# A change to a kernel

A Trainium2 kernel in raw Bass. Each change is traced through the code before it is run; then its result is given, and at the end why.

## The inputs

The reference program's inputs, by name, type and shape:

~~~text
x: float32 [3125, 128]
src: int32 [103125]
dst: int32 [103125]
edge_attr_10: float32 [103125, 10]
edge_attr_4: float32 [103125, 4]
edge_weight: float32 [103125]
node_vec1: float32 [3125, 1]
L0_gnn_W_neigh1: float32 [128, 128]
L0_gnn_b_neigh1: float32 [128]
L0_gnn_W_self1: float32 [128, 128]
L0_gnn_b_self1: float32 [128]
L0_gnn_W_neigh2: float32 [128, 128]
L0_gnn_b_neigh2: float32 [128]
L0_gnn_W_self2: float32 [128, 128]
L0_gnn_b_self2: float32 [128]
L1_gnn_W1: float32 [128, 128]
L1_gnn_b1: float32 [128]
L1_gnn_W2: float32 [128, 64]
L1_gnn_b2: float32 [64]
L1_gnn_W3: float32 [64, 128]
L1_gnn_b3: float32 [128]
L1_gnn_W4: float32 [128, 128]
L1_gnn_b4: float32 [128]
L2_gnn_W_fc1: float32 [10, 100]
L2_gnn_W_fc2: float32 [100, 128]
L2_gnn_W_sc0: float32 [32, 32]
L2_gnn_W_sc1: float32 [32, 32]
L2_gnn_W_l1_0: float32 [32, 32]
L2_gnn_W_l1_1: float32 [32, 32]
L2_gnn_W_l2_0: float32 [64, 32]
L2_gnn_W_l2_1: float32 [64, 32]
L2_gnn_W_alpha: float32 [64, 1]
L3_gnn_ip_w1: float32 [128, 256]
L3_gnn_ip_b1: float32 [256]
L3_gnn_ip_ln_w: float32 [256]
L3_gnn_ip_ln_b: float32 [256]
L3_gnn_ip_w2: float32 [256, 128]
L3_gnn_ip_b2: float32 [128]
L3_gnn_pn_w: float32 [128]
L3_gnn_pn_b: float32 [128]
L3_gnn_ta_w1: float32 [1, 128]
L3_gnn_ta_b1: float32 [128]
L3_gnn_ta_ln_w: float32 [128]
L3_gnn_ta_ln_b: float32 [128]
L3_gnn_ta_w2: float32 [128, 128]
L3_gnn_ta_b2: float32 [128]
L3_gnn_g1_w: float32 [128, 128]
L3_gnn_g1_att_src: float32 [4, 32]
L3_gnn_g1_att_dst: float32 [4, 32]
L3_gnn_g1_ew: float32 [128, 128]
L3_gnn_g1_att_edge: float32 [4, 32]
L3_gnn_g1_b: float32 [128]
L3_gnn_g2_w: float32 [128, 128]
L3_gnn_g2_att_src: float32 [4, 32]
L3_gnn_g2_att_dst: float32 [4, 32]
L3_gnn_g2_ew: float32 [128, 128]
L3_gnn_g2_att_edge: float32 [4, 32]
L3_gnn_g2_b: float32 [128]
L3_gnn_n1_w: float32 [128]
L3_gnn_n1_b: float32 [128]
L3_gnn_n2_w: float32 [128]
L3_gnn_n2_b: float32 [128]
~~~

## The kernel

This version passes the check below. Parts that the changes do not touch are left out, as marked.

~~~python
from contextlib import ExitStack
import numpy as np
import concourse.bass as bass
from concourse import mybir
F32 = mybir.dt.float32
I32 = mybir.dt.int32
BF16 = mybir.dt.bfloat16
F16 = mybir.dt.float16
F8 = mybir.dt.float8e4
U8 = mybir.dt.uint8
ALU = mybir.AluOpType
ACT = mybir.ActivationFunctionType
AX = mybir.AxisListType.X
P = 128
N = 3125
E = 103125
D = 128
MUL = 32
HEADS = 4
C = D // HEADS
BUCKETS = -(-N // P)
NP = BUCKETS * P
TILES = -(-E // P)
EP = TILES * P
RUN = TILES
ITEMS = TILES + BUCKETS - 1
RING = 16
TURNS = -(-ITEMS // RING)
ITEMS_RUN = TURNS * RING
IBLK = -(-ITEMS_RUN // P)
IPAD = IBLK * P
ZR = 13
# ... lines 33 to 41 stand in the diff
CHUNKS = [(c, min(c + 512, NP)) for c in range(0, NP, 512)]
SLOT = 3232
MID = NP // 2
GROUP = 4
QUADS = RING // GROUP
# ... lines 47 to 67 left out
def gnn_kernel(nc, io, out):
    with ExitStack() as ctx:
        def sb(name, shape, dt=F32):
            return ctx.enter_context(nc.sbuf_tensor(name, shape, dt))
        sems = {}
        def S(name):
            if name not in sems:
                sems[name] = ctx.enter_context(nc.semaphore(name))
            return sems[name]
        def dram(name, shape, dt=F32):
            return nc.dram_tensor(name, shape, dt).ap()
        ps = ctx.enter_context(nc.psum_tensor("ps", [P, 8 * 512], F32))
# ... lines 80 to 93 left out
        mem = sb("mem", [P, 7 * SLOT + 20 * RUN])
        big = mem[:, 0:7 * SLOT]
        G = [big[:, i * SLOT:i * SLOT + NP] for i in range(7)]
        edge = mem[:, 7 * SLOT:7 * SLOT + 20 * RUN]
        fillw = edge[:, 0:8 * RUN]
# ... lines 99 to 101 left out
        srcI = sb("srcI", [P, IPAD], I32)
        src_scan = sb("src_scan", [P, RUN], I32)
        keep = sb("keep", [P, RUN])
        still = sb("still", [P, RUN])
        bk_row = sb("bk_row", [1, ITEMS_RUN], I32)
        quad_row = sb("quad_row", [1, ITEMS_RUN // GROUP], I32)
# ... lines 108 to 114 stand in the diff
        nodeid, cnt, rowptr, nextptr, deg, invdeg, has, dinv = (nd(i) for i in range(8))
        a8, aeloop8 = nd(8, 8), nd(16, 8)
        nodei = sb("nodei", [P, 3 * BUCKETS], I32)
# ... lines 118 to 120 left out
        am = gat[:, 16 * BUCKETS:24 * BUCKETS]
# ... lines 122 to 132 left out
        carry_in = sb("carry_in", [P, 8])
        rp_d = dram("rp_d", [NP + P])
# ... lines 135 to 146 stand in the diff
            return a.rearrange("p (a b) -> p a b", b=k)
        deg_bc, xT, attr_bc = G[0], G[1], G[5]
        tile_row = G[2][0:1, 0:IPAD].bitcast(I32)
# ... lines 150 to 173 left out
        ae_ring = G[2][:, IPAD + 4 * TW_COLS:IPAD + 4 * TW_COLS + RING * 8]
        taln_kept, taln = G[5][:, CSPLIT:CSPLIT + D], G[3][:, 4 * TW_COLS:4 * TW_COLS + D]
        tw1_ps, tw2_ps = ps[:, 2 * 512:3 * 512], ps[:, 3 * 512:4 * 512]
        run = big[:, 5 * SLOT:5 * SLOT + 4 * RUN]
        pen_keep = big[:, 6 * SLOT:6 * SLOT + RUN]
        pen_still = big[:, 6 * SLOT + RUN:6 * SLOT + 2 * RUN]
        prob_rows = big[:, 5 * SLOT:5 * SLOT + IBLK * 512]
        ea_ring = big[:, 6 * SLOT:6 * SLOT + RING * P]
        sums, scT = edge[:, 0:2 * NP], edge[:, 2 * NP:3 * NP]
        sums_from_1 = mem[:, 7 * SLOT - 256:7 * SLOT + 2 * NP]
        alphaT, convT = edge[:, 0:NP], edge[:, NP:2 * NP]
        sh_rows = edge[:, 0:IBLK * 512]
        shT = edge[:, 3 * NP:3 * NP + 4 * IPAD]
        after = 3 * NP + 4 * IPAD
# ... lines 188 to 194 left out
        pT = edge[:, 0:4 * IPAD]
        zhot = big[:, SLOT:SLOT + ZR * P].bitcast(BF16)
        zhotT = big[:, SLOT + ZR * P:SLOT + 2 * ZR * P].bitcast(BF16)
        zwork = big[:, SLOT + 2 * ZR * P:3 * SLOT]
        zprod, zmask = zwork[:, 0:ZR * 4 * BUCKETS], zwork[:, 1300:1300 + ZR * BUCKETS]
# ... lines 200 to 207 stand in the diff
        t_time, t_var, t_one = (G[6][:, i * ITEMS_RUN:(i + 1) * ITEMS_RUN] for i in range(3))
        LOADS = 6
        HALF = RING // 2
        INV, INV2 = float(1 / np.sqrt(MUL)), float(1 / np.sqrt(2 * MUL))
# ... lines 212 to 218 stand in the diff
                        part(i, i * 2 + (s - lag), (s - lag) % 2)
                    elif not first:
                        part(i - 1, i * 2 + (s - lag), (s - lag) % 2)
# ... lines 222 to 235 stand in the diff
            return n + 1 if n < 2 else 2 + len(CHUNKS) * (n - 1)
# ... lines 237 to 242 left out
        def group_step(i, g, parts, first=False):
            for part, lag in parts:
                if g >= lag:
# ... lines 246 to 251 stand in the diff
        def alt_flag(eng):
            eng.wait_ge(S("flag"), 1)
            return eng.value_load(flag[0:1, 0:1], min_val=0, max_val=1)
# ... lines 255 to 257 left out
        def _(sp):
            def load(dst, src, sem="loads"):
                sp.dma_start(dst, src).then_inc(S(sem), 16)
            load(big[:, 0:RUN].bitcast(I32), io["dst_ext"][0:EP].rearrange("(p j) -> p j", p=P), "scan_loads")
            load(big[:, RUN:2 * RUN].bitcast(I32), io["dst_ext"][1:EP + 1].rearrange("(p j) -> p j", p=P), "scan_loads")
# ... lines 263 to 269 stand in the diff
            load(t_time, io["ew_jp"].rearrange("(p j) -> p j", p=P), "ew_in")
            load(edgew[:, 0:2 * D], io["edgew"], "ew_in")
            load(edgew[:, 2 * D:4 * D], io["att_edge"].to_broadcast([P, 2 * D]), "ew_in")
# ... lines 273 to 276 left out
            sp.dma_start(rp_d[0:NP].rearrange("(b p) -> p b", p=P), rowptr).then_inc(S("node_out"), 16)
            sp.dma_start(rp_d[NP:NP + P].rearrange("(p b) -> p b", p=P), small[:, 0:1]).then_inc(S("node_out"), 16)
# ... lines 279 to 283 left out
            for r in range(2):
                sp.dma_start(item_d[r].rearrange("(c p) -> p c", p=P),
                             item_i[:, r * IBLK:(r + 1) * IBLK]).then_inc(S("node_out"), 16)
# ... lines 287 to 296 left out
            def store_table(i):
                sp.wait_ge(S("table_rows"), i)
                sp.dma_start(tabs[i - 1].rearrange("(b p) f -> p b f", p=P),
                             G[4].rearrange("p (b f) -> p b f", f=D)).then_inc(S("table_out"), 16)
            def alt_table(n):
                sp.wait_ge(S("y"), pass_done(n))
                sp.dma_start(alt_tab.rearrange("(b p) f -> p b f", p=P),
                             G[2].rearrange("p (b f) -> p b f", f=D)).then_inc(S("alt_table_out"), 16)
# ... lines 305 to 320 left out
            sp.sem_inc(S("ae_out"), 16)
            sp.wait_ge(S("tw_out"), 48)
            sp.wait_ge(S("scaled"), 1)
            def edge_turn(i):
                for g in range(QUADS):
                    sp.wait_ge(S("tw1"), i * QUADS + (g + 1))
# ... lines 327 to 333 stand in the diff
                        for j in range(GROUP):
                            features(g * GROUP + j, io["ea10T"][:, bass.ds(first * P + j * P, P)])
                    with sp.Else():
                        hold(sp, S("hid_ps"), i * QUADS + (g + 1))
                        for j in range(GROUP):
                            t = sp.value_load(tile_row[0:1, bass.ds(i * RING + g * GROUP + j, 1)], min_val=0,
                                              max_val=TILES - 1)
# ... lines 341 to 346 left out
            with sp.Fori(1, TURNS) as i:
                edge_turn(i)
                store_terms(i - 1, i * QUADS + 3)
            store_terms(TURNS - 1, STEPS + 3)
# ... lines 351 to 378 stand in the diff
                             G[4][:, a:b].rearrange("p (b f) -> p b f", f=D)).then_inc(S("out_done"), 16)
            sp.wait_ge(S("out_done"), 16 * len(CHUNKS))
        @block.gpsimd
        def _(pool):
# ... lines 383 to 390 left out
            def gather(dst, table, index, sem):
                pool.indirect_dma_start(dst, None, table, bass.IndirectOffsetOnAxis(index, 0)).then_inc(S(sem), 16)
# ... lines 393 to 400 left out
            def gather_pass(n, table, pre=""):
                with pool.Fori(0, TURNS) as i:
                    for u in range(RING):
                        if u % HALF == 0:
                            hold(pool, S(pre + "idx_ready"), i * 2 + (2 * n * TURNS + u // HALF + 1))
                        gather(rows[:, u * P:(u + 1) * P], table, idx_ring[:, u:u + 1], f"{pre}row_in{u // GROUP}")
            def node_gather(dst, table, sem, width):
                for b in range(BUCKETS):
                    gather(dst[:, b * width:(b + 1) * width], table, end_i[:, b:b + 1], sem)
# ... lines 410 to 415 left out
            for c in range(IBLK):
# ... lines 417 to 448 stand in the diff
                for a, b in CHUNKS:
                    for k, (wt, x) in enumerate(pairs):
                        last = pe.matmul(ps[:, a:b], wt, x[:, a:b], start=(k == 0), stop=(k == len(pairs) - 1))
                last.then_inc(S(sem), 1)
            def turn(x, sem):
                for b in range(BUCKETS):
                    last = pe.transpose(ps[:, b * P:(b + 1) * P], x[:, b * P:(b + 1) * P], ident)
                last.then_inc(S(sem), 1)
            def item_turn(x, sem):
                for c in range(IBLK):
                    xc = x[:, c * 512:(c + 1) * 512].rearrange("p (e h) -> p h e", h=4)
                    for h in range(4):
                        k = 4 * c + h
                        last = pe.transpose(ps[:, k * P:(k + 1) * P], xc[:, h, :], ident)
                last.then_inc(S(sem), 1)
            def norm(xs, n):
                avg = ones[:, 0:P] if len(xs) == 1 else ones[:, P:2 * P]
                for part, sem in ((0, "norm_mean"), (1, "norm_var")):
                    for c, (a, b) in enumerate(CHUNKS):
# ... lines 468 to 472 left out
                        last.then_inc(S(sem), 1)
# ... lines 474 to 483 left out
            def gather_pass(n):
                clear()
                with pe.Fori(0, TURNS) as i:
                    for u in range(RING):
                        b = pe.value_load(bk_row[0:1, bass.ds(i * RING + u, 1)], min_val=0, max_val=BUCKETS - 1)
                        if u % GROUP == 0:
                            pe.wait_ge(S(f"alt_row_in{u // GROUP}"), i * (16 * GROUP) + 16 * GROUP * (n * TURNS + 1))
                        pe.wait_ge(S("alt_item_ready"), i * RING + (n * ITEMS_RUN + u + 1))
                        pe.matmul(ps[:, bass.ds(b * P, P)], rows[:, u * P:(u + 1) * P], hot[:, u * P:(u + 1) * P],
                                  start=False, stop=False, skip_group_check=True).then_inc(S("alt_item_done"), 1)
            def weighted_pass(m):
                clear()
                with pe.Fori(0, TURNS) as i:
                    for g in range(QUADS):
                        one_bucket = pe.value_load(quad_row[0:1, bass.ds(i * QUADS + g, 1)], min_val=0, max_val=BUCKETS)
# ... lines 499 to 511 left out
            def count_edges():
# ... lines 513 to 515 left out
                with pe.Fori(0, TURNS) as i:
                    for u in range(RING):
                        c = u % CRING
                        if c == 0:
                            _, buckets = nc.values_load_multi_w_load_instructions(
                                bk_row[0:1, bass.ds(i * RING + u, CRING)], engines=(mybir.EngineType.PE,), min_val=0,
                                max_val=BUCKETS - 1)
# ... lines 523 to 564 left out
            pe.sem_inc(S("item_done"), RING)
# ... lines 566 to 643 left out
            pe.wait_ge(S("scaled"), 2)
# ... lines 645 to 654 stand in the diff
            def edge_w(i, k, g):
# ... lines 656 to 662 left out
            def by_dest(i, k, g):
                one_bucket = pe.value_load(quad_row[0:1, bass.ds(k, 1)], min_val=0, max_val=BUCKETS)
# ... lines 665 to 678 left out
            def tw_first(i, k, g, begin=False):
                pe.wait_ge(S(f"tw_in{g % 2}"), i * (16 * QUADS // 2) + 16 * (g // 2 + 1))
# ... lines 681 to 706 left out
            parts = [(hidden, 0), (lambda i, k, g: tw_first(i, k, g, True), 0), (edge_w, 1), (tw_second, 1), (by_dest, 3),
# ... lines 708 to 746 left out
            def find_sources(g):
                before = ZLOOK * g
                if g == 0:
                    pe.sem_inc(S("zhot_ps"), 2)
                    pe.sem_inc(S("z_ps"), 2)
# ... lines 752 to 763 left out
            for g in range(2):
# ... lines 765 to 772 left out
                pe.wait_ge(S("a8"), g + 1)
                pe.wait_ge(S("table_rows"), 2 + g)
# ... lines 775 to 778 left out
                small_turn(3 + 3 * g, 8)
# ... lines 780 to 787 stand in the diff
                pe.wait_ge(S("norm_in"), 5 + g)
# ... lines 789 to 797 left out
        def _(act):
# ... lines 799 to 806 left out
                    nc.scalar.activation(xs[0][1][:, a:b], ps[:, a:b], ACT.Sqrt, bias=eps[:]).then_inc(S("norm_std"), 1)
# ... lines 808 to 814 stand in the diff
            act.wait_ge(S("deg"), 1)
            nc.scalar.activation(dinv, deg, ACT.Sqrt, bias=1.0).then_inc(S("sqrt_deg"), 1)
            act.sem_inc(S("count_zeroed"), 1)
# ... lines 818 to 834 left out
            for b in range(BUCKETS):
# ... lines 836 to 838 left out
                else:
                    act.wait_ge(S("count_done"), ITEMS_RUN + CRING)
# ... lines 841 to 899 left out
            def copy_w(i, k, g):
                hold(act, S("w_ps"), k + 3)
                hold(act, S("msg"), k + 1)
                for j in range(GROUP):
                    src = ps[:, 512 + j * P:512 + (j + 1) * P]
                    dst = w_ring[:, ((g % 2) * GROUP + j) * P:((g % 2) * GROUP + j + 1) * P]
# ... lines 906 to 915 left out
            act.sem_inc(S("w_copied"), 2)
            act.sem_inc(S("tw_tanh"), 1)
            parts = [(silu, 0), (copy_w, 1), (tanh, 1)]
# ... lines 919 to 931 left out
            for g in range(2):
# ... lines 933 to 935 left out
                if g == 0:
                    act.sem_inc(S("zhotT"), 2)
                def copy_hot(i, k, s):
                    act.wait_ge(S("zhot_ps"), k + (ZLOOK * g + 3))
# ... lines 940 to 954 stand in the diff
        @block.vector
        def _(dve):
            vec = nc.vector
            count = [0]
            def link(ins):
                count[0] += 1
                ins.then_inc(S("dve_link"), 1)
                dve.wait_ge(S("dve_link"), count[0])
# ... lines 963 to 970 left out
            dve.wait_ge(S("scan_loads"), 48)
# ... lines 972 to 975 left out
            vec.tensor_copy(small[:, 32:40], still[:, RUN - 1:RUN].to_broadcast([P, 8])).then_inc(S("keep_last"), 1)
# ... lines 977 to 1047 left out
            vec.tensor_tensor(cut(G[3][:, 0:IPAD], P), cut(G[3][:, 0:IPAD], P), wide(item_off, P),
                              ALU.subtract).then_inc(S("item_f32"), 1)
            dve.wait_ge(S("item_f32"), 1)
            dve.sem_inc(S("slots_free"), 1)
# ... lines 1052 to 1054 left out
            vec.tensor_copy(srcI[:], ps[:, 1024:1024 + IPAD]).then_inc(S("itemsT_used"), 1)
# ... lines 1056 to 1065 left out
            with dve.Fori(0, TURNS) as i:
                for u in range(RING):
                    c = u % CRING
                    dve.wait_ge(S("count_done"), i * RING + (u + 1))
# ... lines 1070 to 1078 left out
            vec.scalar_tensor_tensor(misfit, high_sum, float(OVER_WEIGHT), all_sum, ALU.mult,
                                     ALU.subtract).then_inc(S("over"), 1)
# ... lines 1081 to 1090 stand in the diff
            link(vec.tensor_copy(buckets_f, bk_row[:]))
            link(vec.tensor_tensor(same, first_b, last_b, ALU.is_equal))
# ... lines 1093 to 1103 left out
            def indices(i, u, pre=""):
                vec.tensor_copy(idx_ring[:, u:u + HALF],
                                srcI[:, bass.ds(i * RING + u, HALF)]).then_inc(S(pre + "idx_ready"), 1)
# ... lines 1107 to 1109 left out
            def passed(m):
                dve.wait_ge(S("item_done"), RING + (m + 1) * ITEMS_RUN)
            def sum_rows(n):
# ... lines 1113 to 1120 left out
                with dve.Else():
                    dve.wait_ge(S("high_part"), pass_done(n))
                    if n in NARROW:
                        vec.tensor_tensor(rest_narrow, cut(G[2], P)[:, :, 0:H2], high_narrow,
                                          ALU.subtract).then_inc(S("rest"), 1)
                        dve.wait_ge(S("middle_part"), n + 1)
                        vec.tensor_tensor(low_narrow, rest_narrow, middle_narrow, ALU.subtract).then_inc(S("low_part"), 1)
                    else:
                        vec.tensor_tensor(rest, G[2], parts16[0], ALU.subtract).then_inc(S("rest"), 1)
                        dve.wait_ge(S("middle_part"), n + 1)
                        vec.tensor_tensor(parts16[2], rest, parts16[1], ALU.subtract).then_inc(S("low_part"), 1)
            def group_heads(k, g):
                return vec.tensor_tensor(cut(hot[:, g * GROUP * P:(g + 1) * GROUP * P], P),
                                         iota[:].unsqueeze(1).to_broadcast([P, GROUP, P]),
                                         wide(dloc[:, bass.ds(k * GROUP, GROUP)], P), ALU.is_equal)
            def weighted_pass(n, m):
# ... lines 1137 to 1147 stand in the diff
                for g in range(QUADS):
                    group_step(0, g, parts, first=True)
# ... lines 1150 to 1206 left out
            dve.sem_inc(S("layer_done"), 1)
            dve.sem_inc(S("conv_in"), 1)
            dve.wait_ge(S("nodevec_in"), 64)
            vec.memset(ea_ring, 0.0)
            vec.memset(tw_ring, 0.0)
            dve.wait_ge(S("lin"), 3)
# ... lines 1213 to 1220 stand in the diff
                y0, y1 = row[:, :, 0:MUL], row[:, :, MUL:P].rearrange("p j (c u) -> p j c u", u=MUL)
                wt = cut(w_ring[:, (g % 2) * 512:(g % 2 + 1) * 512], P)
# ... lines 1223 to 1233 left out
                dve.wait_ge(S(f"row_in{g}"), i * (16 * GROUP) + 16 * GROUP)
# ... lines 1235 to 1249 left out
            def add_up(i, k, g):
                one_bucket = dve.value_load(quad_row[0:1, bass.ds(k, 1)], min_val=0, max_val=BUCKETS)
                with dve.If(one_bucket > 0):
                    dve.wait_ge(S("sums_ps"), k + 3)
                    dve.wait_ge(S("summed"), k * GROUP + 2 * GROUP)
                    dst, o = sums_from_1[:, bass.ds(one_bucket * 256, 256)], sums_at(g, 0)
                    vec.tensor_tensor(dst, dst, ps[:, o:o + 256], ALU.add).then_inc(S("summed"), GROUP)
                with dve.Else():
                    dve.wait_ge(S("sums_ps"), k + 3)
                    for j in range(GROUP):
                        b = dve.value_load(bk_row[0:1, bass.ds(k * GROUP + j, 1)], min_val=0, max_val=BUCKETS - 1)
                        dst, o = sums[:, bass.ds(b * 256, 256)], sums_at(g, j)
# ... lines 1262 to 1281 left out
            parts = [(tw_copy, 3), (tw_relu, 0), (messages, 2), (add_up, 4), (heads, 0)]
# ... lines 1283 to 1289 left out
            dve.wait_ge(S("summed"), ITEMS_RUN + 2 * GROUP)
            dve.sem_inc(S("sums"), 1)
            dve.wait_ge(S("sumsT"), 1)
            dve.wait_ge(S("ae_out"), 16 * (TURNS + 1))
# ... lines 1294 to 1304 left out
            dve.sem_inc(S("layer_done"), 1)
            scans = [0]
            def across(dst, k, penal, op0, op1, init):
# ... lines 1308 to 1310 left out
                vec.tensor_copy(small[:, 32:32 + k], dst[:, RUN - 1, 0:k]).then_inc(S("scan_last"), 1)
# ... lines 1312 to 1316 left out
                for h in range(k):
                    last = vec.scalar_tensor_tensor(dst[:, :, h], pen_still if penal else still[:],
# ... lines 1319 to 1325 stand in the diff
                link(last)
                across(fill_v, 8, False, ALU.mult, ALU.add, 0.0).then_inc(S("run8"), 1)
            def zhots(i, k, s, g):
                dve.wait_ge(S("zhot_ps"), k + (ZLOOK * g + 1))
                for j in range(ZR):
                    last = vec.tensor_scalar(zhot[:, (s * ZR + j) * P:(s * ZR + j + 1) * P], iota16,
                                             src_low[:, bass.ds(k * ZR + j, 1)], None, ALU.is_equal)
                last.then_inc(S("zhot"), 1)
            def select(i, k, s, g):
                n = k + ZLOOK * g
                vec.tensor_tensor(cut(zmask, BUCKETS), iota[:, 0:BUCKETS].unsqueeze(1).to_broadcast([P, ZR, BUCKETS]),
                                  wide(src_high[:, bass.ds(k * ZR, ZR)], BUCKETS),
                                  ALU.is_equal).then_inc(S("zmask"), 1)
                dve.wait_ge(S("z_ps"), n + 3)
                dve.wait_ge(S("zmask"), n + 1)
                for a in range(0, ZR, 5):
                    b = min(a + 5, ZR)
                    last = vec.tensor_tensor(cut(zprod[:, a * 100:b * 100], 4), cut(z_candidates(a, b), 4),
                                             wide(zmask[:, a * BUCKETS:b * BUCKETS], 4), ALU.mult)
                last.then_inc(S("z_masked"), 1)
                dve.wait_ge(S("z_masked"), n + 2)
                dve.wait_ge(S("z_taken"), n + 1)
                vec.tensor_reduce(cut(zsum, 4), zprod.rearrange("p (j s h) -> p j h s", j=ZR, h=4), AX,
# ... lines 1349 to 1368 stand in the diff
                link(vec.tensor_copy(cut(parts[0], 4), asrc))
                link(vec.tensor_tensor(rest_v, asrc, cut(parts[0], 4), ALU.subtract))
# ... lines 1371 to 1373 left out
                link(vec.tensor_copy(iota16, iota[:]))
# ... lines 1375 to 1389 stand in the diff
            vec.tensor_scalar(G[1], G[1], v["lnwb"], v["lnbb"], ALU.mult, ALU.add).then_inc(S("ip_norm"), 1)
# ... lines 1391 to 1396 left out
            for g in range(2):
                a8v, loop8 = cut(a8, 8), cut(aeloop8, 8)
                asrc, adst, aloop = a8v[:, :, 0:4], a8v[:, :, 4:8], loop8[:, :, 4 * g:4 * g + 4]
                dve.wait_ge(S("a8_ps"), g + 1)
                vec.tensor_copy(a8, side[:, 0:8 * BUCKETS]).then_inc(S("a8"), 1)
                dve.wait_ge(S("a8"), g + 1)
                find_sources(g, asrc)
# ... lines 1404 to 1409 stand in the diff
                for h in range(4):
                    last = vec.tensor_tensor_scan(run_v[:, :, h], pen_keep, z_v[:, :, h], -BIG, ALU.add, ALU.max)
                link(last)
                across(run_v, 4, True, ALU.add, ALU.max, -BIG).then_inc(S("runmax"), 1)
                zm, pl, sg, amv = cut(zmax, 4), cut(ploop, 4), cut(sseg, 4), cut(am, 8)
# ... lines 1415 to 1423 left out
                link(vec.tensor_tensor(zm, zm, pl, ALU.max))
                link(vec.tensor_tensor(zm, zm, adst, ALU.add))
# ... lines 1426 to 1435 stand in the diff
                link(across(fill_v, 8, False, ALU.mult, ALU.add, 0.0))
# ... lines 1437 to 1440 left out
                dve.wait_ge(S("prob"), g + 1)
                dve.wait_ge(S("runmax_out"), 16 * (g + 1))
                for h in range(4):
# ... lines 1444 to 1451 stand in the diff
                link(vec.tensor_tensor(sg, sg, wide(has, 4), ALU.mult))
                link(vec.tensor_tensor(sg, sg, pl, ALU.add))
# ... lines 1454 to 1466 left out
                if g == 0:
                    vec.tensor_scalar(G[0], G[0], 1.0, None, ALU.subtract).then_inc(S("gat_in"), 1)
                    dve.wait_ge(S("gat_in"), 2)
            vec.scalar_tensor_tensor(G[0], G[0], 1.0, G[3], ALU.subtract, ALU.add).then_inc(S("norm_in"), 1)
            norm([(G[0], G[2])], 8, "layer_done")
def layouts(x):
    def pad(a, *shape):
        out = np.zeros(shape, a.dtype)
        out[tuple(slice(0, n) for n in a.shape)] = a
        return out
    dst = np.full(EP + 1, NP, np.int32)
    dst[0] = -1
    dst[1:E + 1] = x["dst"]
    src = pad(x["src"], EP)
# ... lines 1481 to 1493 left out
    for c in range(3):
        at, to = (wl2a, 2 * MUL + MUL * c) if c < 2 else (wl2b, 0)
# ... lines 1496 to 1523 left out
    for g in range(2):
        for j, name in enumerate(("src", "dst")):
            for h in range(HEADS):
                att[h * C:(h + 1) * C, 8 * g + 4 * j + h] = x[f"L3_gnn_g{g + 1}_att_{name}"][h]
# ... lines 1528 to 1534 stand in the diff
        "attr": pad(x["node_vec1"], NP, 1).T,
# ... lines 1536 to 1543 left out
def kernel(**inputs):
# ... lines 1545 to 1548 left out
    io = {k: nc.dram_tensor(f"in_{k}", a.shape, mybir.dt.from_np(a.dtype), kind="ExternalInput").ap()
# ... lines 1550 to 1554 left out
~~~

## The check

Each version is built for the chip and then run in the instruction-level simulator with its race detector on. The run must end, and the outputs must be finite and agree with the reference within bounds. A version can fail by a data race, a semaphore race, a deadlock, NaN or inf, wrong values, a read of memory that it has not written, or a refusal by the build. The simulator fills memory that was never written with NaN and refuses most reads of bytes that still belong to an earlier tile.

## Change 1, to the kernel above

~~~diff
--- before.py
+++ after.py
@@ -33,9 +33,15 @@
 ZTURNS = RUN // ZR
 assert ZTURNS * ZR == RUN
 ZLOOK = 42
-ZSIDE = ZLOOK // 2 - 1
-ZHALF = ((0, 7), (7, ZR))
-assert ZLOOK + ZSIDE == ZTURNS
+ZCOLS = ZLOOK * ZR
+ZTILES = TILES - ZCOLS
+ZQUADS = ZTILES // 4
+assert ZQUADS * 4 == ZTILES
+TQUADS = -(-TILES // 4)
+FRONT = 32
+RW = D + HEADS
+ZMAX_AT = (316, 292)
+SEG_AFTER, PROB_AFTER, SSEG_AFTER = 8, 60, 60
 BIG = 1e30
 FAR = float(1 << 20)
 LN_EPS = 1e-5
@@ -108,7 +114,7 @@
         rings = sb("rings", [P, 2 * RING * P])
         rows = rings[:, 0:RING * P]
         hot = rings[:, RING * P:2 * RING * P]
-        idx_ring = sb("idx_ring", [P, 2 * ZR], I32)
+        idx_ring = sb("idx_ring", [P, RING], I32)
         node = sb("node", [P, 24 * BUCKETS])
         def nd(i, k=1):
             return node[:, i * BUCKETS:(i + k) * BUCKETS]
@@ -135,12 +141,13 @@
         item_d = dram("item_d", [2, IPAD], I32)
         alt_tab = dram("alt_tab", [NP, D])
         nodevec_d = dram("nodevec_d", [2, NP])
-        tabs = [dram(f"tab{i}", [NP, D]) for i in range(3)]
+        tabs = [dram(f"tab{i}", [NP, RW if i else D]) for i in range(3)]
+        rows_d = dram("rows_d", [P, (FRONT + ITEMS_RUN + GROUP) * D])
+        z_d = dram("z_d", [EP, 4])
         seg_d = dram("seg_d", [EP, 8])
         run8_d = dram("run8_d", [EP, 8])
         run4_d = [dram(f"run4_{i}", [EP, 4]) for i in range(4)]
         p_d = [dram(f"p_{i}", [EP, 4]) for i in range(2)]
-        asrc_d = dram("asrc", [NP, 4])
         tw_d = dram("tw_d", [3, EW])
         ae_d = dram("ae_d", [EW, 8])
         def cut(a, k):
@@ -200,8 +207,14 @@
         zsum, zrest = zwork[:, 1632:1632 + 4 * ZR], zwork[:, 1700:1800]
         ztab = zwork[:, 1800:1950].bitcast(BF16)
         ident16, iota16 = zwork[:, 1952:2016].bitcast(BF16), zwork[:, 2016:2080].bitcast(F16)
-        src_low, src_high = G[6][:, 0:RUN], G[6][:, RUN:2 * RUN]
-        zring = rows[:, 0:2 * ZR * 4]
+        src_low, src_high = G[6][:, 0:ZCOLS], G[6][:, RUN:RUN + ZCOLS]
+        src_look = src_scan[:, 0:ZCOLS]
+        src_tiles = srcI[:, 0:TQUADS * 4]
+        tile_at = 6 * SLOT + 2 * RUN
+        tile_ring = [mem[:, a:a + GROUP * RW].rearrange("p (t f) -> p t f", f=RW)
+                     for a in (tile_at, tile_at + GROUP * RW, tile_at + 2 * GROUP * RW, 3 * SLOT - GROUP * RW)]
+        assert tile_at + 3 * GROUP * RW <= 7 * SLOT
+        assert SLOT + 2 * ZR * P + 2080 <= 3 * SLOT - GROUP * RW
         edgew = G[6][:, 3 * ITEMS_RUN:3 * ITEMS_RUN + 4 * D]
         z_v, run_v = (a.rearrange("p (j h) -> p j h", h=4) for a in (z, run))
         fill_v, ae_v = (a.rearrange("p (j h) -> p j h", h=8) for a in (fillw, ae))
@@ -212,7 +225,7 @@
         zhot_ps = [ps[:, s * 1024:s * 1024 + ZR * P // 2].bitcast(BF16) for s in range(2)]
         def z_candidates(a, b):
             return ps[:, (4 + a // 5) * 512 + (a % 5) * 100:(4 + a // 5) * 512 + (a % 5 + b - a) * 100]
-        def z_steps(eng, parts, most, gathered=lambda i, s, take, give: None):
+        def z_steps(eng, parts, most):
             def step(i, s, parts, first=False):
                 for part, lag in parts:
                     if s >= lag:
@@ -222,14 +235,9 @@
             last = ZLOOK // 2 - 1
             for s in range(2):
                 step(0, s, parts, first=True)
-                gathered(0, s, False, True)
-            with eng.Fori(1, last) as i:
+            with eng.Fori(1, last + 1) as i:
                 for s in range(2):
                     step(i, s, parts)
-                    gathered(i, s, True, True)
-            for s in range(2):
-                step(last, s, parts)
-                gathered(last, s, True, False)
             for s in range(most):
                 step(last + 1, s, [x for x in parts if x[1] > s])
         def pass_done(n):
@@ -246,6 +254,10 @@
                     part(i, i * QUADS + (g - lag), g - lag)
                 elif not first:
                     part(i - 1, i * QUADS + (g - lag), g - lag + QUADS)
+        def tiles_in(g, slot, q):
+            return GROUP * 16 * (TURNS + g * ((TQUADS - slot + 3) // 4) + q // 4 + 1)
+        def tiles_out(g, slot, n):
+            return 16 * (1 + g * ((TQUADS - slot + 3) // 4) + n)
         def hold(eng, sem, val):
             eng.wait_ge(sem, val)
             eng.sem_inc(S("holds"), 1)
@@ -263,7 +275,7 @@
             load(big[:, 2 * RUN:3 * RUN].bitcast(I32), io["dst_first"].unsqueeze(0).to_broadcast([P, TILES]), "scan_loads")
             load(W[:], io["weights"])
             load(V[:], io["vectors"])
-            load(src_scan[:], io["src_rows"].rearrange("t e -> (t e)").rearrange("(p j) -> p j", p=P))
+            load(src_look, io["src_rows"].rearrange("t e -> (t e)")[ZTILES * P:EP].rearrange("(p j) -> p j", p=P))
             load(wfc1[:], io["wfc1"])
             load(att[:], io["att"])
             load(small[:, 16:20], io["ta_cols"])
@@ -327,7 +339,7 @@
                     sp.dma_start(tw_ring[0:3, g % 2 * TW_COLS:(g % 2 + 1) * TW_COLS],
                                  tw_d[:, bass.ds(i * (QUADS * TW_COLS) + g * TW_COLS, TW_COLS)]).then_inc(S(f"tw_in{g % 2}"), 16)
                     def features(u, columns):
-                        sp.dma_start(ea_ring[0:10, u * P:(u + 1) * P], columns).then_inc(S(f"ea_in{g}"), 16)
+                        sp.dma_start(ea_ring[0:10, u * P:(u + 1) * P], columns).then_inc(S(f"load_in{g}"), 16)
                     first = sp.value_load(quad_tile[0:1, bass.ds(i * QUADS + g, 1)], min_val=0, max_val=TILES)
                     with sp.If(first > 0):
                         hold(sp, S("hid_ps"), i * QUADS + (g + 1))
@@ -351,28 +363,43 @@
             sp.wait_ge(S("ae_out"), 16 * (TURNS + 1))
             sp.wait_ge(S("layer_done"), 3)
             load(ae, ae_d[0:EP].rearrange("(p j) h -> p (j h)", p=P), "ae_in")
+            load(src_tiles, io["src_tiles"], "scan_loads")
             def store_gat(g):
                 sp.wait_ge(S("a8"), g + 1)
-                sp.dma_start(asrc_d.rearrange("(b p) h -> p b h", p=P),
-                             a8.rearrange("p (b h) -> p b h", h=8)[:, :, 0:4]).then_inc(S("asrc_out"), 16)
-                store_table(2 + g)
-            store_gat(0)
-            sp.wait_ge(S("fill_zero"), 1)
-            sp.dma_start(seg_d.rearrange("(p j) h -> p (j h)", p=P), fillw).then_inc(S("seg_zeroed"), 16)
-            sp.wait_ge(S("run8"), 1)
-            sp.dma_start(run8_d.rearrange("(p j) h -> p (j h)", p=P), fillw).then_inc(S("run8_out"), 16)
+                sp.dma_start(tabs[1 + g].rearrange("(b p) f -> p b f", p=P)[:, :, D:RW],
+                             a8.rearrange("p (b h) -> p b h", h=8)[:, :, 0:4]).then_inc(S("table_out"), 16)
+                sp.wait_ge(S("table_rows"), 2 + g)
+                sp.dma_start(tabs[1 + g].rearrange("(b p) f -> p b f", p=P)[:, :, 0:D],
+                             G[4].rearrange("p (b f) -> p b f", f=D)).then_inc(S("table_out"), 16)
+            def spill(slot, q):
+                sp.dma_start(rows_d[:, bass.ds(q * (GROUP * D) + FRONT * D, GROUP * D)].rearrange("p (t f) -> p t f", f=D),
+                             tile_ring[slot][:, :, 0:D]).then_inc(S(f"tile_out{slot}"), 16)
+            def spill_terms(slot, q):
+                sp.dma_start(z_d[bass.ds(q * (GROUP * P), GROUP * P), :].rearrange("(t e) h -> e t h", e=P),
+                             tile_ring[slot][:, :, D:RW]).then_inc(S(f"terms_out{slot}"), 16)
+            for slot in range(4):
+                sp.sem_inc(S(f"tile_out{slot}"), 16)
             for g in range(2):
-                if g:
-                    store_gat(1)
-                sp.wait_ge(S("runmax"), g + 1)
-                sp.dma_start(run4_d[2 * g].rearrange("(p j) h -> p (j h)", p=P), run).then_inc(S("runmax_out"), 16)
-                sp.wait_ge(S("seg_out"), 16 * BUCKETS * (g + 1))
-                sp.wait_ge(S("run8_out"), 16)
-                load(fillw, seg_d.rearrange("(p j) h -> p (j h)", p=P), "seg_in")
-                sp.wait_ge(S("prob"), g + 1)
-                sp.dma_start(p_d[g].rearrange("(p j) h -> p (j h)", p=P), z).then_inc(S("p_out"), 16)
-                sp.wait_ge(S("runsum"), g + 1)
-                sp.dma_start(run4_d[2 * g + 1].rearrange("(p j) h -> p (j h)", p=P), run).then_inc(S("runsum_out"), 16)
+                store_gat(g)
+                with sp.Fori(0, ZQUADS // 4) as i:
+                    for slot in range(4):
+                        hold(sp, S(f"row_in{slot}"), i * (GROUP * 16) + tiles_in(g, slot, slot))
+                        spill_terms(slot, i * 4 + slot)
+                        spill(slot, i * 4 + slot)
+                for q in range(ZQUADS // 4 * 4, ZQUADS):
+                    sp.wait_ge(S(f"row_in{q % 4}"), tiles_in(g, q % 4, q))
+                    spill_terms(q % 4, q)
+                    spill(q % 4, q)
+                for q in range(ZQUADS, -(-ZQUADS // 4) * 4):
+                    sp.wait_ge(S(f"row_in{q % 4}"), tiles_in(g, q % 4, q))
+                    spill(q % 4, q)
+                with sp.Fori(-(-ZQUADS // 4), TQUADS // 4) as i:
+                    for slot in range(4):
+                        hold(sp, S(f"row_in{slot}"), i * (GROUP * 16) + tiles_in(g, slot, slot))
+                        spill(slot, i * 4 + slot)
+                for q in range(TQUADS // 4 * 4, TQUADS):
+                    sp.wait_ge(S(f"row_in{q % 4}"), tiles_in(g, q % 4, q))
+                    spill(q % 4, q)
             for c, (a, b) in enumerate(CHUNKS):
                 sp.wait_ge(S("out_rows"), c + 1)
                 sp.dma_start(out[a:b].rearrange("(b p) f -> p b f", p=P),
@@ -417,32 +444,45 @@
                 gather(sh_rows[:, c * 512:(c + 1) * 512], io["ea4_rows"], item_i[:, IBLK + c:IBLK + c + 1], "sh_rows")
             pool.wait_ge(S("table_out"), 16)
             gather_pass(0, tabs[0])
+            def terms_out(g, slot, q):
+                return 16 * (g * ((ZQUADS - slot + 3) // 4) + q // 4 + 1)
+            def gather_tiles(g, a, b):
+                for t in range(a, b):
+                    slot, q = t // GROUP % 4, t // GROUP
+                    if t % GROUP == 0 and (q >= 4 or g):
+                        pool.wait_ge(S(f"tile_out{slot}"), tiles_out(g, slot, q // 4))
+                        if q >= 4:
+                            pool.wait_ge(S(f"terms_out{slot}"), terms_out(g, slot, min(q - 4, (ZQUADS - 1 - slot) // 4 * 4)))
+                    gather(tile_ring[slot][:, t % GROUP, :], tabs[1 + g], src_tiles[:, t:t + 1], f"row_in{slot}")
+            pool.wait_ge(S("scan_loads"), 64)
             for g in range(2):
-                pool.wait_ge(S("asrc_out"), 16 * (g + 1))
-                with pool.Fori(0, ZSIDE) as i:
-                    for s, (a, b) in enumerate(ZHALF):
-                        hold(pool, S("zidx_ready"), i * 2 + (2 * ZSIDE * g + s + 1))
-                        for u in range(a, b):
-                            gather(zring[:, u * 4:(u + 1) * 4], asrc_d, idx_ring[:, u:u + 1], f"z_in{s}")
+                pool.wait_ge(S("table_out"), 16 + 32 * (g + 1))
+                at = ZMAX_AT[g]
+                gather_tiles(g, 0, at)
                 if g == 0:
                     pool.wait_ge(S("run8_out"), 16)
                     node_gather(aeloop8, run8_d, "aeloop_rows", 8)
                 pool.wait_ge(S("runmax_out"), 16 * (g + 1))
                 node_gather(zmax, run4_d[2 * g], "zmax_rows", 4)
-                pool.wait_ge(S("am"), g + 1)
+                gather_tiles(g, at, at + SEG_AFTER)
+                at += SEG_AFTER
+                pool.wait_ge(S("am"), 2 * g + 1)
                 pool.wait_ge(S("seg_zeroed"), 16)
                 for b in range(BUCKETS):
                     pool.indirect_dma_start(
                         seg_d, bass.IndirectOffsetOnAxis(start_i[:, b:b + 1], 0), am[:, b * 8:(b + 1) * 8], None,
                         bounds_check=EP - 1, oob_is_err=False).then_inc(S("seg_out"), 16)
+                gather_tiles(g, at, at + PROB_AFTER)
+                at += PROB_AFTER
                 pool.wait_ge(S("p_out"), 16 * (g + 1))
-                pool.wait_ge(S("runsum_out"), 16 * (g + 1))
                 for c in range(IBLK):
                     gather(prob_rows[:, c * 512:(c + 1) * 512], p_d[g].rearrange("(t e) h -> t (e h)", e=P),
                            item_i[:, IBLK + c:IBLK + c + 1], "prob_rows")
+                gather_tiles(g, at, at + SSEG_AFTER)
+                at += SSEG_AFTER
+                pool.wait_ge(S("runsum_out"), 16 * (g + 1))
                 node_gather(sseg, run4_d[2 * g + 1], "sseg_rows", 4)
-                pool.wait_ge(S("table_out"), 16 * (2 + g))
-                gather_pass(1 + g, tabs[1 + g])
+                gather_tiles(g, at, TQUADS * GROUP)
         @block.tensor
         def _(pe):
             def dense(pairs, sem):
@@ -645,10 +685,10 @@
             turn(G[2], "rowsT")
             pe.wait_ge(S("table_rows"), 1)
             pe.wait_ge(S("sh_rows"), 16 * IBLK)
-            item_turn(sh_rows, "shT_ps")
-            pe.wait_ge(S("shT"), 1)
+            item_turn(sh_rows, "columns_ps")
+            pe.wait_ge(S("columns"), 1)
             def hidden(i, k, g):
-                pe.wait_ge(S(f"ea_in{g}"), i * (16 * GROUP) + 16 * GROUP)
+                pe.wait_ge(S(f"load_in{g}"), i * (16 * GROUP) + 16 * GROUP)
                 pe.wait_ge(S("silu"), k + 2)
                 pe.matmul(ps[0:100, 0:512], wfc1[:],
                           ea_ring[:, g * GROUP * P:(g + 1) * GROUP * P], start=True, stop=True).then_inc(S("hid_ps"), 1)
@@ -780,8 +820,8 @@
                 small_turn(4 + 3 * g, 4)
                 pe.wait_ge(S("prob_rows"), 16 * IBLK * (g + 1))
                 pe.wait_ge(S("table_rows"), 2 + g)
-                item_turn(prob_rows, "pT_ps")
-                pe.wait_ge(S("pT"), g + 1)
+                item_turn(prob_rows, "columns_ps")
+                pe.wait_ge(S("columns"), g + 2)
                 weighted_pass(g)
                 pe.wait_ge(S("gat_rows"), g + 1)
                 turn(G[2], "gatT")
@@ -808,7 +848,7 @@
             def rows_out(n):
                 act.wait_ge(S("rowsT"), n)
                 if n > 1:
-                    act.wait_ge(S("table_out"), 16 * (n - 1))
+                    act.wait_ge(S("table_out"), 16 + 32 * (n - 2))
                 nc.scalar.copy(G[4], acc).then_inc(S("table_rows"), 1)
             act.wait_ge(S("tw_prep"), 4)
             nc.scalar.activation(t_var, t_var, ACT.Sqrt, bias=eps[:]).then_inc(S("tw_std"), 1)
@@ -940,15 +980,62 @@
                     act.wait_ge(S("z_ps"), k + (ZLOOK * g + 1))
                     nc.scalar.copy(zhotT[:, s * ZR * P:(s + 1) * ZR * P], zhot_ps[s]).then_inc(S("zhotT"), 1)
                 z_steps(act, [(copy_hot, 0)], 0)
-                act.wait_ge(S("lp"), g + 1)
+                act.wait_ge(S("z_taken"), ZLOOK * (g + 1) + 1)
+                act.dma_start(z_d[ZTILES * P:EP].rearrange("(p j) h -> p (j h)", p=P),
+                              z[:, 0:ZCOLS * 4]).then_inc(S("z_out"), 16)
+                if g == 0:
+                    act.wait_ge(S("run8"), 1)
+                    act.dma_start(seg_d.rearrange("(p j) h -> p (j h)", p=P), fillw).then_inc(S("seg_zeroed"), 16)
+                act.wait_ge(S("z_out"), 16 * (g + 1))
+                for slot in range(4):
+                    act.wait_ge(S(f"terms_out{slot}"), 16 * (g + 1) * ((ZQUADS - slot + 3) // 4))
+                act.dma_start(z, z_d.rearrange("(p j) h -> p (j h)", p=P)).then_inc(S("scan_in"), 16)
+                if g == 0:
+                    act.wait_ge(S("run8"), 2)
+                    act.dma_start(run8_d.rearrange("(p j) h -> p (j h)", p=P), fillw).then_inc(S("run8_out"), 16)
+                act.wait_ge(S("runmax"), g + 1)
+                act.dma_start(run4_d[2 * g].rearrange("(p j) h -> p (j h)", p=P), run).then_inc(S("runmax_out"), 16)
+                act.wait_ge(S("am"), 2 * g + 2)
                 nc.scalar.activation(ploop, ploop, ACT.Exp).then_inc(S("ploop"), 1)
+                act.wait_ge(S("seg_out"), 16 * BUCKETS * (g + 1))
+                act.wait_ge(S("run8_out"), 16)
+                act.dma_start(fillw, seg_d.rearrange("(p j) h -> p (j h)", p=P)).then_inc(S("scan_in"), 16)
                 act.wait_ge(S("alpha"), g + 1)
                 nc.scalar.activation(z, z, ACT.Exp).then_inc(S("prob"), 1)
+                act.wait_ge(S("prob"), g + 1)
+                act.dma_start(p_d[g].rearrange("(p j) h -> p (j h)", p=P), z).then_inc(S("p_out"), 16)
+                act.wait_ge(S("runsum"), g + 1)
+                act.dma_start(run4_d[2 * g + 1].rearrange("(p j) h -> p (j h)", p=P), run).then_inc(S("runsum_out"), 16)
+                def load_rows(i, q, tiles_done):
+                    for slot in range(4):
+                        hold(act, S(f"tile_out{slot}"), tiles_done(slot))
+                    k = i * QUADS + q
+                    one_bucket = act.value_load(quad_row[0:1, bass.ds(k, 1)], min_val=0, max_val=BUCKETS)
+                    with act.If(one_bucket > 0):
+                        hold(act, S("item_done"), k * GROUP + (g * ITEMS_RUN + GROUP))
+                        act.dma_start(rows[:, q * GROUP * P:(q + 1) * GROUP * P],
+                                      rows_d[:, bass.ds((k * GROUP + (FRONT + 1) - one_bucket) * D, GROUP * D)]
+                                      ).then_inc(S(f"load_in{q}"), 16)
+                        act.sem_inc(S(f"load_in{q}"), 48)
+                    with act.Else():
+                        hold(act, S("item_done"), k * GROUP + (g * ITEMS_RUN + GROUP))
+                        for j in range(GROUP):
+                            u = q * GROUP + j
+                            b = act.value_load(bk_row[0:1, bass.ds(i * RING + u, 1)], min_val=0, max_val=BUCKETS - 1)
+                            act.dma_start(rows[:, u * P:(u + 1) * P],
+                                          rows_d[:, bass.ds((i * RING + (u + FRONT) - b) * D, D)]
+                                          ).then_inc(S(f"load_in{q}"), 16)
+                with act.Fori(0, TQUADS // 4) as i:
+                    for q in range(QUADS):
+                        load_rows(i, q, lambda slot: i * 16 + tiles_out(g, slot, 1 if slot <= q else 0))
+                for i in range(TQUADS // 4, TURNS):
+                    for q in range(QUADS):
+                        load_rows(i, q, lambda slot: tiles_out(g, slot, (min(i * QUADS + q, TQUADS - 1) - slot) // 4 + 1))
                 norm([(G[0], G[2])], 6 + g)
                 act.wait_ge(S("elu_min"), g + 1)
                 nc.scalar.activation(G[2], G[2], ACT.Exp).then_inc(S("elu_exp"), 1)
             norm([(G[0], G[2])], 8)
-            act.wait_ge(S("table_out"), 16 * 3)
+            act.wait_ge(S("table_out"), 16 + 32 * 2)
             for c, (a, b) in enumerate(CHUNKS):
                 act.wait_ge(S("outT"), c + 1)
                 nc.scalar.copy(G[4][:, a:b], ps[:, a:b]).then_inc(S("out_rows"), 1)
@@ -1081,10 +1168,10 @@
             dve.wait_ge(S("over_ps"), 1)
             vec.tensor_scalar(flag[:], side[0:1, 0:1], (-E + OVER_WEIGHT / 2) / P, None, ALU.is_gt).then_inc(S("flag"), 1)
             alt = alt_flag(dve)
-            def item_columns(dst, sem, n):
+            def item_columns(dst, n):
                 vec.tensor_copy(dst.rearrange("p (c k h) -> p c h k", c=IBLK, h=4),
-                                ps[:, 0:4 * IPAD].rearrange("p (c h k) -> p c h k", c=IBLK, h=4)).then_inc(S(sem), 1)
-                dve.wait_ge(S(sem), n)
+                                ps[:, 0:4 * IPAD].rearrange("p (c h k) -> p c h k", c=IBLK, h=4)).then_inc(S("columns"), 1)
+                dve.wait_ge(S("columns"), n)
             dve.wait_ge(S("item_in"), 32)
             buckets_f, same = rows[0:1, 0:ITEMS_RUN], hot[0:1, 0:ITEMS_RUN // GROUP]
             first_b, last_b = (cut(buckets_f, GROUP)[:, :, j] for j in (0, GROUP - 1))
@@ -1137,11 +1224,10 @@
                 def heads(i, k, g):
                     if g % 2 == 0:
                         hold(dve, S("item_done"), i * RING + (m * ITEMS_RUN + g * GROUP + HALF))
-                        indices(i, g * GROUP)
                     group_heads(k, g)
                 def weigh(i, k, g):
                     group = rows[:, g * GROUP * P:(g + 1) * GROUP * P]
-                    dve.wait_ge(S(f"row_in{g}"), i * (16 * GROUP) + 16 * GROUP * (n * TURNS + 1))
+                    dve.wait_ge(S(f"load_in{g}"), i * (16 * GROUP) + 16 * GROUP * (n * TURNS + 1))
                     vec.tensor_tensor(cut(group, C), cut(group, C), wide(pT[:, bass.ds(k * (4 * GROUP), 4 * GROUP)], C),
                                       ALU.mult).then_inc(S("item_ready"), 1)
                 parts = [(heads, 0), (weigh, 2)]
@@ -1213,8 +1299,8 @@
             vec.scalar_tensor_tensor(scT, acc, INV, attr_bc, ALU.mult, ALU.mult).then_inc(S("scaled"), 1)
             dve.wait_ge(S("lin"), 4)
             vec.scalar_tensor_tensor(G[2], acc, INV, attr_bc, ALU.mult, ALU.mult).then_inc(S("scaled"), 1)
-            dve.wait_ge(S("shT_ps"), 1)
-            item_columns(shT, "shT", 1)
+            dve.wait_ge(S("columns_ps"), 1)
+            item_columns(shT, 1)
             link(vec.memset(sums, 0.0))
             def messages(i, k, g):
                 row = cut(rows[:, g * GROUP * P:(g + 1) * GROUP * P], P)
@@ -1319,7 +1405,7 @@
                                                     carry_in[:, h:h + 1], dst[:, :, h], op0, op1)
                 return last
             def run_ae():
-                vec.memset(fillw, 0.0).then_inc(S("fill_zero"), 1)
+                vec.memset(fillw, 0.0).then_inc(S("run8"), 1)
                 dve.wait_ge(S("seg_zeroed"), 16)
                 for h in range(8):
                     last = vec.tensor_tensor_scan(fill_v[:, :, h], keep[:], ae_v[:, :, h], 0.0, ALU.mult, ALU.add)
@@ -1349,20 +1435,11 @@
                                   ALU.add).then_inc(S("z_sum"), 1)
                 hold(dve, S("z_sum"), n + 1)
                 vec.tensor_copy(z[:, bass.ds(k * (ZR * 4), ZR * 4)], zsum).then_inc(S("z_taken"), 1)
-            def z_take(i, s, before):
-                a, b = ZHALF[s]
-                hold(dve, S(f"z_in{s}"), i * (16 * (b - a)) + 16 * (b - a) * (before + 1))
-                vec.tensor_copy(z[:, bass.ds(i * (ZR * 4) + (ZLOOK * ZR + a) * 4, (b - a) * 4)],
-                                zring[:, a * 4:b * 4]).then_inc(S("z_gathered"), 1)
-            def z_index(i, s):
-                a, b = ZHALF[s]
-                vec.tensor_copy(idx_ring[:, a:b],
-                                src_scan[:, bass.ds(i * ZR + (ZLOOK * ZR + a), b - a)]).then_inc(S("zidx_ready"), 1)
             def find_sources(g, asrc):
                 dve.wait_ge(S("table_rows"), 2 + g)
-                link(vec.tensor_scalar(src_low.bitcast(I32), src_scan[:], 7, None, ALU.arith_shift_right))
+                link(vec.tensor_scalar(src_low.bitcast(I32), src_look, 7, None, ALU.arith_shift_right))
                 link(vec.tensor_copy(src_high, src_low.bitcast(I32)))
-                link(vec.tensor_copy(src_low, src_scan[:]))
+                link(vec.tensor_copy(src_low, src_look))
                 link(vec.scalar_tensor_tensor(src_low, src_high, -float(P), src_low, ALU.mult, ALU.add))
                 rest_v = cut(zrest, 4)
                 parts = [ztab[:, i * 100:(i + 1) * 100] for i in range(3)]
@@ -1375,15 +1452,7 @@
                 if g == 0:
                     dve.sem_inc(S("z_masked"), 1)
                     dve.sem_inc(S("z_taken"), 1)
-                before = ZSIDE * g
-                def gathered(i, s, take, give):
-                    if take:
-                        z_take(i - 1, s, before)
-                    if give:
-                        z_index(i, s)
-                z_steps(dve, [(lambda i, k, s: zhots(i, k, s, g), 0), (lambda i, k, s: select(i, k, s, g), 2)], 2,
-                        gathered)
-                dve.wait_ge(S("z_gathered"), 2 * (before + ZSIDE))
+                z_steps(dve, [(lambda i, k, s: zhots(i, k, s, g), 0), (lambda i, k, s: select(i, k, s, g), 2)], 2)
                 dve.wait_ge(S("z_taken"), ZLOOK * (g + 1) + 1)
             norm([(G[0], G[2]), (G[1], G[3])], 4)
             vec.tensor_scalar(G[0], G[0], v["lnwa"], v["lnba"], ALU.mult, ALU.add)
@@ -1404,6 +1473,7 @@
                 if g == 0:
                     dve.wait_ge(S("ae_in"), 16)
                     run_ae()
+                dve.wait_ge(S("scan_in"), 32 * g + 16)
                 link(vec.tensor_tensor(z_v, z_v, ae_v[:, :, 4 * g:4 * g + 4], ALU.add))
                 link(vec.tensor_scalar(pen_keep, keep[:], 1.0, BIG, ALU.subtract, ALU.mult))
                 link(vec.tensor_scalar(pen_still, still[:], 1.0, BIG, ALU.subtract, ALU.mult))
@@ -1426,10 +1496,10 @@
                 link(vec.tensor_tensor(pl, pl, adst, ALU.add))
                 link(vec.tensor_copy(amv[:, :, 0:4], adst))
                 vec.scalar_tensor_tensor(amv[:, :, 4:8], zm, 0.2, zm, ALU.mult, ALU.max).then_inc(S("am"), 1)
-                dve.wait_ge(S("am"), g + 1)
+                dve.wait_ge(S("am"), 2 * g + 1)
                 link(vec.scalar_tensor_tensor(pl, pl, 0.2, pl, ALU.mult, ALU.max))
-                vec.tensor_tensor(pl, pl, amv[:, :, 4:8], ALU.subtract).then_inc(S("lp"), 1)
-                dve.wait_ge(S("seg_in"), 16 * (g + 1))
+                vec.tensor_tensor(pl, pl, amv[:, :, 4:8], ALU.subtract).then_inc(S("am"), 1)
+                dve.wait_ge(S("scan_in"), 32 * (g + 1))
                 for h in range(8):
                     last = vec.tensor_tensor_scan(fill_v[:, :, h], keep[:], fill_v[:, :, h], 0.0, ALU.mult, ALU.add)
                 link(last)
@@ -1444,8 +1514,8 @@
                     last = vec.tensor_tensor_scan(run_v[:, :, h], keep[:], z_v[:, :, h], 0.0, ALU.mult, ALU.add)
                 link(last)
                 across(run_v, 4, False, ALU.mult, ALU.add, 0.0).then_inc(S("runsum"), 1)
-                dve.wait_ge(S("pT_ps"), g + 1)
-                item_columns(pT, "pT", g + 1)
+                dve.wait_ge(S("columns_ps"), g + 2)
+                item_columns(pT, g + 2)
                 weighted_pass(1 + g, g)
                 dve.wait_ge(S("sseg_rows"), 16 * BUCKETS * (g + 1))
                 dve.wait_ge(S("ploop"), g + 1)
@@ -1528,7 +1598,7 @@
     return {
         "xT": pad(x["x"], NP, D).T,
         "dst_ext": dst, "dst_rows": dst[1:].reshape(TILES, P), "dst_first": dst[1::P],
-        "src_rows": src.reshape(TILES, P),
+        "src_rows": src.reshape(TILES, P), "src_tiles": pad(src.reshape(TILES, P).T, P, TQUADS * 4),
         "ea4_rows": pad(x["edge_attr_4"], EP, 4).reshape(TILES, 4 * P),
         "ea10T": np.concatenate([np.zeros((10, P), np.float32), pad(x["edge_attr_10"], EP + GROUP * P, 10).T], axis=1),
         "ew_jp": pad(x["edge_weight"], EW).reshape(TURNS, P, RING).transpose(0, 2, 1).reshape(-1),
~~~

### Trace

1. The diff in order.
- Constants: ZCOLS, ZTILES, ZQUADS, TQUADS, FRONT, RW and the AFTER points.
- `idx_ring` narrows to RING. DRAM `tabs[1:]` widen to 132 columns; `rows_d` and `z_d` are new.
- `src_low`/`src_high` shrink; `src_look`, `src_tiles` and `tile_ring` are new views.
- `z_steps` loses its gather hook; `tiles_in`/`tiles_out` are new.
- sp: shorter `src_look` load, `ea_in` becomes `load_in`, `src_tiles` load, split table stores, spills. The run4, p, seg and run8 DMAs leave sp.
- pool: `gather_tiles` interleaved with the node gathers; the `runsum_out` wait moves.
- pe/dve: `columns_ps`/`columns` merge two pairs of names.
- act: takes over the removed DMAs and adds `load_rows`.
- dve: `scan_in` replaces `seg_in`, `am` absorbs `lp`, `run8` absorbs `fill_zero`.
- layouts: `src_tiles`.

2. Sizes. TILES = 806, ITEMS_RUN = 832, TURNS = 52, IBLK = 7. ZCOLS = 42*13 = 546, ZTILES = 260, ZQUADS = 65, TQUADS = 202. The look-up tail holds 128*546 = 69888 edges, and 103168 - 33280 = 69888, so both `p j` views fit. `src_tiles` is 808 wide inside IPAD = 896. Sizes agree.

3. Does `tile_ring` overlap live bytes? tile_at = 19392 + 1612 = 21004. Three slots of 528 end at 22588, under 22624. `pen_keep` and `pen_still` end at 21004. The fourth slot is 9168..9696, inside G[2]. The assert puts the used part of `zwork` at most at 8640. Slot 3 is written only after `table_out` reaches 48 or 80, later than the table rows. It is spilled before the last `load_rows` can finish, which the pass needs before its result. No clash is found in the printed lines.

4. Can the `row_in`/`tile_out` counts be off? Quads per slot are 51, 51, 50, 50. Pass 0 left 64*52 on each `row_in`. sp's first trip, slot 0, g=0 waits 64*(52+1); trip i adds 64. The tails are q=64, then 65..67, then Fori(17,50), then 200 and 201. `tile_out` starts at 16; reuse at q=4 waits 32, the first spill of that slot. Terms spills for slot 0 number 17 per g, since (65+3)//4 = 17, and `terms_out` for q=68 clamps to quad 64, giving 16*17. These match.

5. Does `load_rows` read unwritten `rows_d`? The column is item + 32 - bucket, where `one_bucket` carries bucket + 1, hence FRONT + 1. The last item 831 in bucket 24 gives tile 807 after FRONT, and 808 tiles are spilled. At i=50, q=0 the slots wait for 51, 50, 50, 50 spills: quads 200, 197, 198, 199. That covers everything an item at or below that place needs. `load_in` gets 16+48 in one branch and 4*16 in the other, matching `weigh` at 64*(n*TURNS+1) after edge turns left 64*52. The count closes.

6. Is there a cycle? act waits for `terms_out` of all 65 quads before the `z` load. pool gathers 79 quads (316/4) before its first wait on act's `runmax_out`, and sp spills them without waiting on act. For g=1, 292/4 = 73 quads, also above 65. The later pauses are served by DVE and act without needing later tiles, and `load_rows` comes after act has stored `runsum`. No cycle shows.

7. Can a shared semaphore be met by the wrong increment? `table_out` now takes 32 per g. The a8 store of g=1 is issued by sp only after its spill loops, whose gathers stood behind `table_out` 48, so act's wait at 48 is met by the earlier stores. For `am`, `2 * g + 1` then `2 * g + 2` are both incremented by DVE in order. `run8` 1 and 2 also come from DVE, with `seg_zeroed` between them. `scan_in` alternates with DVE steps between: the z load gives 32g+16, the fillw load 32(g+1). These hold.

8. Now the moved wait in pool. Formerly `p_out` and then `runsum_out` stood before the `prob_rows` gathers. Now pool has `pool.wait_ge(S("p_out"), 16 * (g + 1))`, then the seven gathers into `prob_rows`, then 60 tile gathers, and only then `pool.wait_ge(S("runsum_out"), 16 * (g + 1))`. Which bytes does `prob_rows` occupy? `prob_rows = big[:, 5 * SLOT:5 * SLOT + IBLK * 512]` is columns 16160..19744. `run = big[:, 5 * SLOT:5 * SLOT + 4 * RUN]` is columns 16160..19384. `run` lies wholly inside `prob_rows`, and neither line is changed.

9. Who uses `run` in that window? DVE waits `prob` at g+1 and `runmax_out`, then scans: `vec.tensor_tensor_scan(run_v[:, :, h], keep[:], z_v[:, :, h], ...)` for four heads, then `across(run_v, ...)` rereads and rewrites it and increments `runsum`. act then waits `runsum` and issues the DMA `run` to `run4_d[2 * g + 1]`, incrementing `runsum_out`.

10. Does anything else hold the gathers until then? `p_out` comes from act's DMA of `z`, issued after `prob`, the same event that releases DVE's scan. It depends on neither the scan nor `runsum`. The 60 tile gathers before it (PROB_AFTER) wait only on `tile_out` and `terms_out`, fed by sp, which never waits on `runsum` now. Queue time may delay pool, but delay is not order. The Trainium skill's DMA page also gives the completion semaphore as the ordering a kernel author has, and pool has not waited on `runsum_out` here, so the gather, on pool's queue and not act's, is likewise unordered against act's read of `run`. The first gather, c=0, writes columns 16160..16672, inside `run`, against a DVE writer and a DMA reader. This happens for g=0 and again for g=1.

11. Remaining places. pe waits `prob_rows` at 16*7*(g+1) before the transposes, and `columns` is counted 1, 2, 3 consistently. `prob_rows` also covers 352 columns of `pen_keep`, whose use ended with the `runmax` scan, earlier than `prob`. These add nothing.

12. Weighing. The `prob_rows` gather beside the running sum in `run` lacks any wait on every schedule. Corrupted sums could follow, but the unordered accesses themselves are met first by the race detector. The forecast is a data race on the `run`/`prob_rows` columns in the first attention group.

Verdict before the run: it fails with a data race (chance of passing: 6 in 100).

### Result

The version failed with a data race.

~~~text
RaceCondition: Single-core race (core 0)
WRITE(mem) without proper synchronization with prior op WRITE(mem) which is DVE instruction #5322, but this WRITE is only synchronized with DVE instructions through #5321. The current op is SDMA packets on SWDGE queue 0 (qPoolDynamic) engines 0,1,2,3,4,5,6,7,8,9,10,11,12,13,14,15 (#1337 on engine 0).
Prior Instruction I-25274 : DVE TensorScalarPtr wait:S[runmax_out]>=16 out=[dt.float32@mem_set+16160:[[38744, 128], [4, 806]]] in=[dt.float32@keep_set:[[806, 128], [1, 806]], 0, dt.float32@mem_set+35520:[[38744, 128], [4, 806]]] op0=AluOpType.mult reverse0=False op1=AluOpType.add reverse1=False apply_transpose=False is_tensor_scalar_addr=False is_scalar_tensor_tensor=True is_tensor_tensor_scan=True negate_second_output=False 
Current Instruction I-3677 :  PL DMACopy out=[dt.float32@mem_set+16160:[[38744, 128], [1, 512]]] in=[dt.float32@p_0_set:[[512, 806], [1, 512]], dt.int32@item_i_set+7:[[14, 128], [1, 1]], R[Pool_last_index_3675]] queue=qPoolDynamic mode=Copy oob_is_err=True cce_op=AluOpType.bypass single_packet=False ant_dge_precooked=False  update:S[prob_rows]+=16
~~~

## Trying a fix

Steps 8 to 10 found this fault. DVE #5322 is the head-0 scan writing 806 steps of 4 columns from `mem` column 16160; the DMACopy updating `prob_rows` is the c=0 gather, 512 columns from 16160. The repair restores `runsum_out` before those gathers.

~~~diff
--- before.py
+++ after.py
@@ -476,4 +476,5 @@
                 at += PROB_AFTER
                 pool.wait_ge(S("p_out"), 16 * (g + 1))
+                pool.wait_ge(S("runsum_out"), 16 * (g + 1))
                 for c in range(IBLK):
                     gather(prob_rows[:, c * 512:(c + 1) * 512], p_d[g].rearrange("(t e) h -> t (e h)", e=P),
@@ -481,5 +482,4 @@
                 gather_tiles(g, at, at + SSEG_AFTER)
                 at += SSEG_AFTER
-                pool.wait_ge(S("runsum_out"), 16 * (g + 1))
                 node_gather(sseg, run4_d[2 * g + 1], "sseg_rows", 4)
                 gather_tiles(g, at, TQUADS * GROUP)
~~~

`runsum_out` follows act's read of `run`, which follows DVE's last `across` write, so both are ordered before the first `prob_rows` gather in each group. The later `node_gather` of `sseg` remains behind the same wait in pool's order. The scan and its store need no later tile, so no cycle is added, and no count or space changes. The remaining risk is a second fault in the new `load_rows`, semaphores or `tile_ring` that the early stop hid. Chance of passing: 86 in 100.

The patched version passed the check.

The pass confirms that the restored wait orders `run`'s scan and store before the `prob_rows` gathers, with no deadlock; the patched version was not run on a chip. It cures the fault. It gives up the early start of the `prob_rows` gathers, and the 60 `SSEG_AFTER` tile gathers now also stand behind `runsum_out`. Calling those tile gathers before that wait would keep their overlap; no run tested it.

## Why change 1 failed

Where two views share bytes and engines or DMAs that nothing else orders use them, a wait, direct or through a chain of waits, must stand between the last user of one and the first writer of the other. Both view lines stood before the change as well; `pool.wait_ge(S("runsum_out"), 16 * (g + 1))` ahead of the seven gathers protected them, because by then `run` had been scanned and stored.

A chip could be harmed (not run): the code has no ordering wait, and the Trainium skill's DMA page gives the completion semaphore as the ordering a kernel author has. Gathered probabilities can overwrite running sums.

The trace in hindsight. The forecast was right, and steps 8 to 10 decided it. That the write named is the first head's scan is new from the message. One false detail: step 3 says "The fourth slot is 9168..9696, inside G[2]"; G[2] ends at 6464 + 3200 = 9664, so the slot runs 32 columns past it. This has no bearing on the fault. Step 3's clearance of G[2] also rests partly on left-out lines. The patched version keeps the tile ring, the counts of steps 4 and 5 and the shared semaphores of step 7, so those doubts are settled for the check. The failing run stopped in the first group, so the g=1 recurrence in step 10 was not shown.

To carry over. When a change moves a semaphore wait past a DMA to start it earlier, list every buffer view that shares bytes with that DMA's destination, and check that some remaining wait, direct or through a chain, still covers their last writer and reader. Check the last writer of its source in the same way.
